# A change to a kernel

A Trainium2 kernel in raw Bass. Each change is traced through the code before it is run; then its result is given, and at the end why.

## The inputs

From the reference program:

~~~python
kernel_name = 'mk_dlrm_tower_d1_rec_r8_3235a7'
~~~

The reference program's inputs, by name, type and shape:

~~~text
r_dense_x: float32 [2048, 128]
ids: int32 [2048, 26]
tbl_0: float32 [1250, 128]
tbl_1: float32 [125000, 128]
tbl_2: float32 [1000, 128]
tbl_3: float32 [1000, 128]
tbl_4: float32 [1250, 128]
tbl_5: float32 [12500, 128]
tbl_6: float32 [12500, 128]
tbl_7: float32 [1000, 128]
tbl_8: float32 [12500, 128]
tbl_9: float32 [1000, 128]
tbl_10: float32 [1000, 128]
tbl_11: float32 [1000, 128]
tbl_12: float32 [1250, 128]
tbl_13: float32 [1250, 128]
tbl_14: float32 [12500, 128]
tbl_15: float32 [1250, 128]
tbl_16: float32 [12500, 128]
tbl_17: float32 [1250, 128]
tbl_18: float32 [1000, 128]
tbl_19: float32 [1250, 128]
tbl_20: float32 [1250, 128]
tbl_21: float32 [1000, 128]
tbl_22: float32 [1000, 128]
tbl_23: float32 [12500, 128]
tbl_24: float32 [1250, 128]
tbl_25: float32 [1000, 128]
W_top1: float32 [479, 512]
b_top1: float32 [512]
W_top2: float32 [512, 256]
b_top2: float32 [256]
W_top3: float32 [256, 1]
~~~

## The kernel

This version passes the check below.

~~~python
from contextlib import ExitStack
from itertools import product
import numpy as np
import concourse.bass as bass
from concourse import mybir
F32 = mybir.dt.float32
F32R = mybir.dt.float32r
I32 = mybir.dt.int32
ALU = mybir.AluOpType
ACT = mybir.ActivationFunctionType
P = 128
FIELDS = 26
VECS = FIELDS + 1
SLOT = 32
PER_MM = P // SLOT
QS = P // PER_MM
TILES_PER_CHUNK = 2
FGROUP = 4
LOOKED_UP = [2, 3, 7, 9, 10, 18]
GROUPS = [[0, 4, 8, 12], [1, 6, 11, 16], [13, 14, 15], [5, 17], [19, 20, 21], [22, 23, 24, 25]]
GATHERED = [f for group in GROUPS for f in group]
assert sorted(GATHERED + LOOKED_UP) == list(range(FIELDS))
BANK = 512
PAIRS = FIELDS * VECS // 2
RUNS = [[6, 7, 8, 9, 10, 12, 14, 16, 18, 20, 22, 24, 26], [1, 2, 3, 4, 5, 11, 13, 15, 17, 19, 21, 23, 25]]
RUN_PAIRS = [sum(run) for run in RUNS]
assert sorted(RUNS[0] + RUNS[1]) == list(range(1, VECS)) and all(P < n < 2 * P for n in RUN_PAIRS)
LEFT = RUN_PAIRS[1] - P
RUN_AT = [0, RUN_PAIRS[0] + max(LEFT, SLOT)]
INTER = RUN_AT[1] + RUN_PAIRS[1] - RUNS[1][-1] + SLOT
SAMPLE_STEPS = [(run[k], RUN_AT[n] + sum(run[:k])) for k in range(len(RUNS[0])) for n, run in enumerate(RUNS)]
ENDS = [1 + max(step for step, (f, at) in enumerate(SAMPLE_STEPS) if f in run and at < start + P)
        for run, start in zip(RUNS, RUN_AT)]
PAIR_STEPS = [(0, P, ENDS[0]), (RUN_AT[1], P, ENDS[1]), (P, PAIRS - 2 * P, FIELDS + 1)]
COPIED = FIELDS + 1
GRAM_M = P - SLOT + FIELDS
GRAM_Q = 8
def dlrm_tower(nc, x_cols, ids, lookup_ids, tables, w1, b1, w2, b2, w3, y):
    D, B = x_cols.shape
    T = B // P
    CHUNKS = T // TILES_PER_CHUNK
    H1, H2 = w1.shape[1], w2.shape[1]
    M1, M2 = H1 // P, H2 // P
    NCOL = TILES_PER_CHUNK * P
    SQ = TILES_PER_CHUNK * QS
    PAIR_CHUNKS = [(c, min(P, PAIRS - c)) for c in range(0, PAIRS, P)]
    assert len(PAIR_CHUNKS) == len(PAIR_STEPS)
    K1 = len(PAIR_CHUNKS) + 1
    ROWS = tables[LOOKED_UP[0]].shape[0]
    KT = -(-ROWS // P)
    KP = ROWS // KT
    assert all(tables[f].shape[0] == ROWS == KT * KP for f in LOOKED_UP)
    NL = len(LOOKED_UP)
    ONEHOTS = NL // 2
    assert NL == 2 * ONEHOTS
    x_v = x_cols.rearrange("d (t p) -> d t p", t=T)
    ids_v = ids.rearrange("(p t) f -> p t f", t=T)
    y_v = y.rearrange("(p t) o -> p (t o)", t=T)
    with ExitStack() as ctx:
        def sb(name, shape, dt=F32):
            return ctx.enter_context(nc.sbuf_tensor(name, shape, dt))
        def ps(name, shape):
            return ctx.enter_context(nc.psum_tensor(name, shape, F32))
        def sem(name):
            return ctx.enter_context(nc.semaphore(name))
        idx = [sb(f"idx{s}", [P, FIELDS], I32) for s in range(2)]
        rows = [sb(f"rows{s}", [P, len(GATHERED), D]) for s in range(2)]
        place = {f: n for n, f in enumerate(GATHERED)}
        vecs = sb("vecs", [P, TILES_PER_CHUNK, QS, PER_MM, SLOT])
        staged = [sb(f"staged{b}", [P, KT * D]) for b in range(2)]
        table_hi = sb("table_hi", [KP, NL, KT, D], F32R)
        table_lo = sb("table_lo", [KP, NL, KT, D], F32R)
        row_no_i = sb("row_no_i", [KP, KT], I32)
        row_no = sb("row_no", [KP, KT])
        ids_bc = [sb(f"ids_bc{h}", [KP, ONEHOTS, NCOL], I32) for h in range(2)]
        onehot = sb("onehot", [KP, ONEHOTS, KT, NCOL], F32R)
        gram = sb("gram", [P, FIELDS, TILES_PER_CHUNK, QS])
        inter = sb("inter", [P, TILES_PER_CHUNK, INTER])
        pairs_hi = sb("pairs_hi", [P, len(PAIR_CHUNKS), NCOL], F32R)
        pairs_lo = sb("pairs_lo", [P, len(PAIR_CHUNKS), NCOL], F32R)
        dense_next = sb("dense_next", [P, NCOL])
        dense_hi = sb("dense_hi", [P, NCOL], F32R)
        dense_lo = sb("dense_lo", [P, NCOL], F32R)
        hid1 = [sb(f"hid1_{b}", [P, NCOL]) for b in range(2)]
        hid1_hi = sb("hid1_hi", [P, M1, NCOL], F32R)
        hid1_lo = sb("hid1_lo", [P, M1, NCOL], F32R)
        hid2 = sb("hid2", [P, M2, NCOL])
        w1_hi = sb("w1_hi", [P, K1, H1], F32R)
        w1_lo = sb("w1_lo", [P, K1, H1], F32R)
        w2_hi = sb("w2_hi", [P, M1, H2], F32R)
        w2_lo = sb("w2_lo", [P, M1, H2], F32R)
        w3_sb = sb("w3_sb", [P, M2])
        b1_sb = sb("b1_sb", [P, M1])
        b2_sb = sb("b2_sb", [P, M2])
        y_sb = sb("y_sb", [P, T])
        ident = sb("ident", [P, P])
        tr_ps = [ps(f"tr_ps{b}", [P, FGROUP, P]) for b in range(2)]
        gram_ps = [ps(f"gram_ps{b}", [P, 2, BANK]) for b in range(2)]
        tower_ps = [ps(f"tower_ps{b}", [P, BANK]) for b in range(2)]
        weights_loaded = sem("weights_loaded")
        staged_loaded = [sem(f"staged_loaded{b}") for b in range(2)]
        staged_hi = sem("staged_hi")
        staged_split = sem("staged_split")
        hi_ready = sem("hi_ready")
        hid1_split = sem("hid1_split")
        row_no_done = sem("row_no_done")
        row_no_ready = sem("row_no_ready")
        ids_bc_loaded = [sem(f"ids_bc_loaded{h}") for h in range(2)]
        onehot_ready = [sem(f"onehot_ready{n}") for n in range(ONEHOTS)]
        idx_loaded = [sem(f"idx_loaded{s}") for s in range(2)]
        rows_loaded = [[sem(f"rows_loaded{s}_{g}") for g in range(len(GROUPS))] for s in range(2)]
        dense_loaded = sem("dense_loaded")
        ident_zeroed = sem("ident_zeroed")
        ident_ready = sem("ident_ready")
        pads_ready = sem("pads_ready")
        samples_up = [sem(f"samples_up{s}") for s in range(TILES_PER_CHUNK)]
        dense_ready = sem("dense_ready")
        tr_ready = sem("tr_ready")
        tr_evac = sem("tr_evac")
        gram_ready = sem("gram_ready")
        gram_evac = [sem(f"gram_evac{b}") for b in range(2)]
        tower_ready = sem("tower_ready")
        tower_evac = [sem(f"tower_evac{b}") for b in range(2)]
        y_stored = sem("y_stored")
        pool_gate = sem("pool_gate")
        pe_gate = sem("pe_gate")
        NG = len(GROUPS)
        TRS = NL + TILES_PER_CHUNK * NG
        GR = QS // GRAM_Q
        GRS = TILES_PER_CHUNK * GR
        SPLITS = 1 + len(PAIR_CHUNKS)
        def between(a, b):
            out, used = [], 0
            for n, step in enumerate(a):
                out.append(step)
                until = len(b) * (n + 1) // len(a)
                out += b[used:until]
                used = until
            return out + b[used:]
        N_P = len(PAIR_CHUNKS)
        S0, S1, S2, S3, H0 = 18, 6, 12, 26, 20
        def of(chunk, stage, *counts):
            return [(chunk, stage, *at) for at in product(*counts)]
        rows_of = lambda s: of(0, "rows", [s], range(NG))
        grams_of = lambda s: of(0, "gram", [s], range(GR))
        samples_of = lambda s: of(0, "samples", [s], range(COPIED))
        onehots_of = lambda h: of(1, "onehots", [h], range(ONEHOTS), range(KT))
        before = lambda steps: [(chunk - 1, *step) for chunk, *step in steps]
        lookups = of(1, "lookup", range(NL))
        pairs, layer1s = of(-1, "pairs", range(N_P)), of(-1, "layer1", range(M1))
        layer2s, layer3s = of(-1, "layer2", range(M2)), of(-1, "layer3", range(TILES_PER_CHUNK))
        dense_vector = of(0, "dense vector")
        START = (dense_vector
                 + between(between(before(lookups[ONEHOTS:]), rows_of(0)[:3]) + between(rows_of(0)[3:], pairs[:2]),
                           before(samples_of(1)[S2:]))
                 + between(between(grams_of(0), pairs[2:] + layer1s[:3]), onehots_of(0)[:H0]))
        ROUND = (START
                 + between(layer1s[3:] + between(rows_of(1)[:-1], layer2s), onehots_of(0)[H0:] + samples_of(0)[:S0])
                 + rows_of(1)[-1:] + layer3s + of(0, "dense")
                 + between(grams_of(1), samples_of(0)[S0:])
                 + samples_of(1)[:S1]
                 + between(lookups[:ONEHOTS], between(onehots_of(1), samples_of(1)[S1:S2])))
        own = lambda steps: [(chunk + 1, *step) for chunk, *step in steps]
        LAST = (START
                + between(layer1s[3:] + between(rows_of(1)[:-1], layer2s), samples_of(0)[:S0])
                + rows_of(1)[-1:] + layer3s + of(0, "dense")
                + between(grams_of(1), samples_of(0)[S0:])
                + of(0, "layer1 step", [N_P], range(M1))
                + samples_of(1)[:S3] + own(pairs[:1]) + samples_of(1)[S3:] + own(pairs[1:2])
                + of(0, "layer1 step", [0], range(2)) + own(pairs[2:]) + of(0, "layer1 step", [0], range(2, M1))
                + of(0, "layer1 step", range(1, N_P), range(M1)) + of(0, "layer1 sum", range(M1))
                + of(0, "layer2 step", range(M1), range(M2)) + of(0, "layer2 sum", range(M2)) + own(layer3s))
        FILL = []
        for n in range(ONEHOTS):
            FILL += of(1, "onehots", [0], [n], range(KT)) + of(1, "split", [n])
        for n in range(ONEHOTS):
            FILL += of(1, "lookup", [n]) + of(1, "onehots", [1], [n], range(KT)) + of(1, "split", [ONEHOTS + n])
        TR_USE = {tuple(at): n for n, at in enumerate(
            [at for ahead in (1, 0) for chunk, *at in ROUND if chunk == ahead and at[0] in ("lookup", "rows")])}
        assert len(TR_USE) == TRS and all(TR_USE["lookup", n] < TR_USE["rows", 0, NG - 1] for n in range(NL))
        AT_P = 0
        AT_1 = AT_P + N_P
        AT_2 = AT_1 + M1
        AT_3 = AT_2 + M2
        USES = AT_3 + 1
        assert USES % 2 == 0 and TRS % 2 == 0 and GRS % 2 == 0
        def chunks_of_w1(c, n):
            return [(w1_hi[0:n, c, :], w1_lo[0:n, c, :], w1[c * P:c * P + n, :])]
        pair_rows = [chunks_of_w1(c, size)[0] for c, (at, size) in enumerate(PAIR_CHUNKS)]
        dense_rows = (w1_hi[:, K1 - 1, :], w1_lo[:, K1 - 1, :], w1[PAIRS:PAIRS + D, :])
        LOADS = [[(table_hi[:, n].rearrange("p k d -> p (k d)"), table_lo[:, n].rearrange("p k d -> p (k d)"),
                   tables[f].rearrange("(p k) d -> p (k d)", k=KT))] for n, f in enumerate(LOOKED_UP)]
        w1_parts = pair_rows + [dense_rows]
        LOADS += [w1_parts[c:c + 2] for c in range(0, K1, 2)]
        LOADS += [[(w2_hi[:, c, :], w2_lo[:, c, :], w2[c * P:(c + 1) * P, :]) for c in range(M1)]]
        def staged_at(load):
            at = 0
            for hi, lo, src in LOADS[load]:
                rows_, cols = src.shape
                yield staged[load % 2][0:rows_, at:at + cols], hi, lo, src
                at += cols
        def staged_count(load):
            return 16 * sum(len(LOADS[n]) for n in range(load % 2, load + 1, 2))
        def gathered(g, chunks):
            return 16 * len([f for f in GROUPS[g] if f < FIELDS]) * chunks
        def transposed(s, chunks):
            return TRS * (chunks - 1) + TR_USE["rows", s, NG - 1] + 1
        def drain_bank(m):
            return gram_ps[m // 2][:, m % 2]
        def lookup_out(n):
            return tr_ps[TR_USE["lookup", n] % 2][:, 0:TILES_PER_CHUNK, :]
        block = ctx.enter_context(nc.Block())
        @block.sync
        def _(sp):
            def load_ids_bc(h, chunk):
                sp.dma_start(ids_bc[h][:], lookup_ids[h * ONEHOTS:(h + 1) * ONEHOTS, bass.ds(chunk * NCOL, NCOL)]
                             .unsqueeze(0).to_broadcast([KP, ONEHOTS, NCOL])).then_inc(ids_bc_loaded[h], 16)
            def load_next_ids_bc(h, chunk):
                sp.wait_ge(onehot_ready[ONEHOTS - 1], 2 * chunk - 1 + h)
                load_ids_bc(h, chunk)
            def load_idx(s, i):
                t = bass.ds(i * TILES_PER_CHUNK + s, 1)
                sp.dma_start(idx[s][:], ids_v[:, t, :].rearrange("p a f -> p (a f)")).then_inc(idx_loaded[s], 16)
            def load_dense(i):
                tiles = bass.ds(i * TILES_PER_CHUNK, TILES_PER_CHUNK)
                sp.dma_start(dense_next[:].rearrange("d (t p) -> d t p", t=TILES_PER_CHUNK),
                             x_v[:, tiles, :]).then_inc(dense_loaded, 16)
            def load_tiles(i):
                for s in range(TILES_PER_CHUNK):
                    sp.wait_ge(tr_ready, transposed(s, i))
                    load_idx(s, i)
                sp.wait_ge(dense_ready, i + 1)
                load_dense(i)
            load_idx(0, 0)
            load_ids_bc(0, 0)
            for n in range(len(LOADS)):
                if n >= 2:
                    sp.wait_ge(staged_split, n - 1)
                for dst, _, _, src in staged_at(n):
                    sp.dma_start(dst, src).then_inc(staged_loaded[n % 2], 16)
                if n == 1:
                    load_idx(1, 0)
                    load_dense(0)
                    load_ids_bc(1, 0)
                if n == NL:
                    load_next_ids_bc(0, 1)
            with sp.Fori(1, CHUNKS - 1) as i:
                load_next_ids_bc(1, i)
                load_tiles(i)
                load_next_ids_bc(0, i + 1)
            load_next_ids_bc(1, CHUNKS - 1)
            load_tiles(CHUNKS - 1)
            for b in range(2):
                sp.wait_ge(tower_evac[b], CHUNKS * USES // 2 + 1)
            sp.dma_start(y_v, y_sb[:]).then_inc(y_stored, 16)
            sp.wait_ge(y_stored, 16)
        @block.gpsimd
        def _(pool):
            pool.memset(ident[:], 0.0).then_inc(ident_zeroed, 1)
            pool.wait_ge(ident_zeroed, 1)
            pool.affine_select(out=ident[:], in_=ident[:], compare_op=ALU.not_equal, fill=1.0, base=0,
                               pattern=[[-1, P]], channel_multiplier=1).then_inc(ident_ready, 1)
            pool.iota(row_no_i[:], pattern=[[1, KT]], base=0, channel_multiplier=KT).then_inc(row_no_done, 1)
            def gather_tile(i, s, first=False):
                if not first:
                    pool.wait_ge(tr_ready, transposed(s, i))
                pool.wait_ge(idx_loaded[s], 16 * i + 16)
                pool.sem_inc(pool_gate)
                for g, group in enumerate(GROUPS):
                    for f in group:
                        if f < FIELDS:
                            pool.indirect_dma_start(
                                out=rows[s][:, place[f], :], out_offset=None, in_=tables[f][:, :],
                                in_offset=bass.IndirectOffsetOnAxis(ap=idx[s][:, f:f + 1], axis=0),
                            ).then_inc(rows_loaded[s][g], 16)
            for s in range(TILES_PER_CHUNK):
                gather_tile(0, s, first=True)
            with pool.Fori(1, CHUNKS) as i:
                for s in range(TILES_PER_CHUNK):
                    gather_tile(i, s)
        @block.tensor
        def _(pe):
            pe.wait_ge(ident_ready, 1)
            def look_up(i, n, first=False):
                pe.wait_ge(tr_evac, TRS * i + TR_USE["lookup", n] + 1)
                pe.wait_ge(onehot_ready[n % ONEHOTS], 2 * i + n // ONEHOTS + 1)
                if first:
                    pe.wait_ge(staged_split, n + 1)
                products = [(part, k) for part in (table_hi, table_lo) for k in range(KT)]
                for part, k in products:
                    last = nc.tensor.matmul(lookup_out(n), part[:, n, k, :], onehot[:, n % ONEHOTS, k, :],
                                            start=(part, k) == products[0], stop=(part, k) == products[-1])
                last.then_inc(tr_ready, 1)
            def transpose_rows(i, s, g):
                group = GROUPS[g]
                n = TR_USE["rows", s, g]
                pe.wait_ge(rows_loaded[s][g], gathered(g, i + 1))
                pe.wait_ge(tr_evac, TRS * i + n + 1)
                for k, f in enumerate(group):
                    last = nc.tensor.transpose(tr_ps[n % 2][:, k, :], rows[s][:, place[f], :], ident[:])
                last.then_inc(tr_ready, 1)
            def gram_products(i, s, r):
                if r == 0:
                    pe.wait_ge(tr_evac, transposed(s, i + 1) + 2)
                n = s * GR + r
                pe.wait_ge(gram_evac[n % 2], 2 * (GRS // 2 * i + n // 2 + 1))
                for k in range(GRAM_Q):
                    q = r * GRAM_Q + k
                    o = gram_ps[n % 2][0:GRAM_M, k // 4, (k % 4) * PER_MM * FIELDS:(k % 4 + 1) * PER_MM * FIELDS]
                    last = nc.tensor.matmul(o, vecs[:, s, q, :, :].rearrange("p j f -> p (j f)")[:, 0:GRAM_M],
                                            vecs[:, s, q, :, 1:VECS], start=True, stop=True)
                last.then_inc(gram_ready, 1)
            def tower_bank(i, n):
                pe.wait_ge(tower_evac[n % 2], USES // 2 * i + n // 2 + 1)
                return tower_ps[n % 2]
            def tower_evacuated(i, n):
                for b in range(2):
                    pe.wait_ge(tower_evac[b], USES // 2 * i + (n + 1 - b) // 2 + 1)
            def pairs_up(i, c):
                at, size, done = PAIR_STEPS[c]
                for up in samples_up:
                    pe.wait_ge(up, COPIED * i + done + 2)
                o = tower_bank(i, AT_P + c)
                for s in range(TILES_PER_CHUNK):
                    last = nc.tensor.transpose(o[0:size, s * P:(s + 1) * P], inter[:, s, at:at + size], ident[:])
                last.then_inc(tower_ready, 1)
            def products(out, w_hi, w_lo, x_hi, x_lo, first, last):
                nc.tensor.matmul(out, w_hi, x_hi, start=first, stop=False)
                nc.tensor.matmul(out, w_hi, x_lo, start=False, stop=False)
                return nc.tensor.matmul(out, w_lo, x_hi, start=False, stop=last)
            def layer1_step(out, c, m):
                size = PAIR_CHUNKS[c][1] if c < N_P else D
                w_hi, w_lo = (w[0:size, c, m * P:(m + 1) * P] for w in (w1_hi, w1_lo))
                x_hi, x_lo = ((pairs_hi[0:size, c, :], pairs_lo[0:size, c, :]) if c < N_P
                              else (dense_hi[:], dense_lo[:]))
                return products(out, w_hi, w_lo, x_hi, x_lo, c == N_P, c == N_P - 1)
            def layer1(i, m):
                if m == 0:
                    pe.wait_ge(dense_ready, i + 2)
                    tower_evacuated(i, AT_1)
                o = tower_bank(i, AT_1 + m)[:, 0:NCOL]
                for c in [N_P] + list(range(N_P)):
                    last = layer1_step(o, c, m)
                last.then_inc(tower_ready, 1)
            def layer2_step(out, c, m):
                w_hi, w_lo = (w[:, c, m * P:(m + 1) * P] for w in (w2_hi, w2_lo))
                return products(out, w_hi, w_lo, hid1_hi[:, c, :], hid1_lo[:, c, :], c == 0, c == M1 - 1)
            def layer2(i, m):
                if m == 0:
                    pe.wait_ge(hid1_split, M1 * (i + 1) + 2)
                o = tower_bank(i, AT_2 + m)[:, 0:NCOL]
                for c in range(M1):
                    last = layer2_step(o, c, m)
                last.then_inc(tower_ready, 1)
            def drain_layer1(i, c, m):
                if m == 0 and c == N_P:
                    pe.wait_ge(dense_ready, i + 2)
                    for b in range(2):
                        pe.wait_ge(gram_evac[b], 2 * (GRS // 2 * (i + 1) + 1))
                elif m == 0:
                    n = AT_P + c
                    pe.wait_ge(tower_evac[n % 2], USES // 2 * i + n // 2 + 2)
                last = layer1_step(drain_bank(m)[:, 0:NCOL], c, m)
                if c == N_P - 1:
                    last.then_inc(tower_ready, 1)
            def drain_layer2(i, c, m):
                if m == 0:
                    pe.wait_ge(hid1_split, M1 * i + c + 3)
                last = layer2_step(tower_ps[(AT_2 + m) % 2][:, 0:NCOL], c, m)
                if c == M1 - 1:
                    last.then_inc(tower_ready, 1)
            def layer3(i, s):
                if s == 0:
                    tower_evacuated(i, AT_3)
                o = tower_bank(i, AT_3)
                for c in range(M2):
                    last = nc.tensor.matmul(o[:, s:s + 1], hid2[:, c, s * P:(s + 1) * P], w3_sb[:, c:c + 1],
                                            start=c == 0, stop=c == M2 - 1)
                if s == TILES_PER_CHUNK - 1:
                    last.then_inc(tower_ready, 1)
            stages = {"rows": transpose_rows, "gram": gram_products, "pairs": pairs_up,
                      "layer1": layer1, "layer2": layer2, "layer3": layer3,
                      "layer1 step": drain_layer1, "layer2 step": drain_layer2}
            def take_round(i, chunks, first=False, steps=ROUND):
                for chunk, stage, *at in steps:
                    if chunk in chunks:
                        if stage == "lookup":
                            look_up(i + chunk, *at, first)
                        elif stage in stages:
                            stages[stage](i + chunk, *at)
            take_round(-1, [1], first=True, steps=FILL)
            take_round(0, [0, 1], first=True)
            pe.wait_ge(staged_split, len(LOADS))
            pe.wait_ge(weights_loaded, 16 * 3)
            with pe.Fori(1, CHUNKS - 1) as i:
                take_round(i, [-1, 0, 1])
            take_round(CHUNKS - 1, [-1, 0], steps=LAST)
        def evacuate(eng, copy, quads, relu=None, make_onehots=None, subtract=None):
            act_too = subtract is None
            def split_load(load):
                parts = list(staged_at(load))
                if act_too:
                    eng.wait_ge(staged_loaded[load % 2], staged_count(load))
                    for whole, hi, lo, _ in parts:
                        last = copy(hi, whole)
                    last.then_inc(staged_hi, 1)
                else:
                    eng.wait_ge(staged_hi, load + 1)
                    for whole, hi, lo, _ in parts:
                        last = subtract(lo, whole, hi)
                    last.then_inc(staged_split, 1)
            def evac_lookup(i, n):
                if act_too:
                    eng.wait_ge(tr_ready, TRS * i + TR_USE["lookup", n] + 1)
                    out = vecs[:, :, :, :, LOOKED_UP[n]].rearrange("p s q j -> p s j q")
                    src = lookup_out(n).rearrange("p s (j q) -> p s j q", j=PER_MM)
                    copy(out, src).then_inc(tr_evac, 1)
            def evac_rows(i, s, g):
                if not act_too:
                    return
                group = GROUPS[g]
                n = TR_USE["rows", s, g]
                step = group[1] - group[0]
                eng.wait_ge(tr_ready, TRS * i + n + 1)
                out = vecs[:, s, :, :, group[0]:group[-1] + 1:step].rearrange("p q j f -> p f j q")
                src = tr_ps[n % 2][:, 0:len(group), :].rearrange("p f (j q) -> p f j q", j=PER_MM)
                copy(out, src).then_inc(tr_evac, 1)
            def evac_gram(i, s, r, first_round):
                n = s * GR + r
                eng.wait_ge(gram_ready, GRS * i + n + 1)
                if r == 0 and not first_round:
                    eng.wait_ge(samples_up[s], COPIED * i + 2)
                for j in quads:
                    quad = slice(j * SLOT, min((j + 1) * SLOT, GRAM_M))
                    src = gram_ps[n % 2][quad, :, 0:4 * PER_MM * FIELDS].rearrange(
                        "p b (k j f) -> p b k j f", k=4, j=PER_MM)[:, :, :, j, :]
                    out = gram[quad, :, s, r * GRAM_Q:(r + 1) * GRAM_Q].rearrange("p f (b k) -> p b k f", b=2)
                    last = copy(out, src)
                last.then_inc(gram_evac[n % 2], 1)
            def samples(i, s, step):
                if step == 0:
                    for b in range(2):
                        eng.wait_ge(gram_evac[b], 2 * (GRS // 2 * i + (s + 1) * GR // 2 + 1))
                if step == FIELDS:
                    eng.wait_ge(samples_up[s], COPIED * i + step + 2)
                    made = nc.vector.tensor_copy(inter[:, s, RUN_PAIRS[0]:RUN_PAIRS[0] + LEFT],
                                                 inter[:, s, RUN_AT[1] + P:RUN_AT[1] + P + LEFT])
                else:
                    eng.wait_ge(samples_up[s], COPIED * i + step + 1)
                    f, at = SAMPLE_STEPS[step]
                    made = nc.vector.transpose(inter[:, s, at:at + SLOT], gram[:, f - 1, s, :])
                made.then_inc(samples_up[s], 1)
            def dense_vector(i):
                if act_too:
                    eng.wait_ge(dense_loaded, 16 * (i + 1))
                    copy(vecs[:, :, :, :, FIELDS].rearrange("p s q j -> p s j q"),
                         dense_next[:].rearrange("p (s j q) -> p s j q", s=TILES_PER_CHUNK, j=PER_MM))
            def keep_dense(i):
                if act_too:
                    copy(dense_hi[:], dense_next[:]).then_inc(hi_ready, 1)
                else:
                    eng.wait_ge(hi_ready, SPLITS * i + 1)
                    subtract(dense_lo[:], dense_next[:], dense_hi[:]).then_inc(dense_ready, 1)
            def evac_tower(i, stage, at):
                stage, *draining = stage.split()
                if "step" in draining:
                    return
                n = {"pairs": AT_P, "layer1": AT_1, "layer2": AT_2, "layer3": AT_3}[stage] + at
                o = drain_bank(at) if stage == "layer1" and draining else tower_ps[n % 2]
                if stage == "pairs":
                    size = PAIR_CHUNKS[at][1]
                    src = o[0:size, 0:NCOL]
                    hi, lo = (part[0:size, at, :] for part in (pairs_hi, pairs_lo))
                    if act_too:
                        eng.wait_ge(tower_ready, USES * i + n + 1)
                        copy(hi, src).then_inc(hi_ready, 1)
                    else:
                        eng.wait_ge(hi_ready, SPLITS * i + at + 2)
                        subtract(lo, src, hi).then_inc(tower_evac[n % 2], 1)
                    return
                if stage == "layer1":
                    bias = b1_sb[:, at:at + 1]
                    if act_too:
                        eng.wait_ge(tower_ready, USES * i + n + 1)
                        relu(hid1_hi[:, at, :], o[:, 0:NCOL], bias)
                        eng.wait_ge(hid1_split, M1 * i + at + 1)
                        relu(hid1[at % 2][:], o[:, 0:NCOL], bias).then_inc(tower_evac[n % 2], 1)
                    else:
                        eng.wait_ge(tower_evac[n % 2], USES // 2 * i + n // 2 + 2)
                        subtract(hid1_lo[:, at, :], hid1[at % 2][:], hid1_hi[:, at, :]).then_inc(hid1_split, 1)
                    return
                if not act_too:
                    return
                if stage == "layer2":
                    eng.wait_ge(tower_ready, USES * i + n + 1)
                    relu(hid2[:, at, :], o[:, 0:NCOL], b2_sb[:, at:at + 1]).then_inc(tower_evac[n % 2], 1)
                elif at == TILES_PER_CHUNK - 1:
                    eng.wait_ge(tower_ready, USES * i + AT_3 + 1)
                    copy(y_sb[:, bass.ds(i * TILES_PER_CHUNK, TILES_PER_CHUNK)],
                         tower_ps[AT_3 % 2][:, 0:TILES_PER_CHUNK]).then_inc(tower_evac[AT_3 % 2], 1)
            def take_round(i, chunks, first=False, steps=ROUND):
                weights = iter(range(NL, len(LOADS)) if first else [])
                for chunk, stage, *at in steps:
                    if chunk not in chunks:
                        continue
                    if stage == "rows":
                        evac_rows(i, *at)
                    elif stage == "gram":
                        evac_gram(i, *at, first)
                        if (load := next(weights, None)) is not None:
                            split_load(load)
                    elif stage == "split":
                        split_load(*at)
                    elif stage == "dense vector":
                        dense_vector(i)
                    elif stage == "dense":
                        keep_dense(i)
                    elif stage == "lookup":
                        evac_lookup(i + chunk, *at)
                    elif stage not in ("samples", "onehots"):
                        evac_tower(i + chunk, stage, at[0])
                    elif not act_too:
                        {"samples": samples, "onehots": make_onehots}[stage](i + chunk, *at)
            if act_too:
                for _ in range(2):
                    eng.sem_inc(tr_evac)
                for b in range(2):
                    eng.sem_inc(tower_evac[b])
            else:
                for s in range(TILES_PER_CHUNK):
                    for _ in range(2):
                        eng.sem_inc(samples_up[s])
                for _ in range(2):
                    eng.sem_inc(hid1_split)
                eng.sem_inc(dense_ready)
            for b in range(2):
                eng.sem_inc(gram_evac[b])
            take_round(-1, [1], steps=FILL)
            eng.wait_ge(pads_ready, 3)
            eng.wait_ge(weights_loaded, 16 * 3)
            take_round(0, [0, 1], first=True)
            with eng.Fori(1, CHUNKS - 1) as i:
                take_round(i, [-1, 0, 1])
            take_round(CHUNKS - 1, [-1, 0], steps=LAST)
        @block.vector
        def _(dve):
            def copy(o, a):
                return nc.vector.tensor_copy(o, a)
            for s in range(TILES_PER_CHUNK):
                nc.vector.memset(vecs[:, s, :, :, VECS:SLOT], 0.0).then_inc(pads_ready, 1)
            dve.wait_ge(pads_ready, TILES_PER_CHUNK)
            nc.vector.memset(gram[P - SLOT:P, :, :, :], 0.0).then_inc(pads_ready, 1)
            dve.wait_ge(row_no_done, 1)
            nc.vector.tensor_copy(row_no[:], row_no_i[:]).then_inc(row_no_ready, 1)
            dve.wait_ge(row_no_ready, 1)
            def make_onehots(i, h, o, k):
                if h == 1 and k == 0:
                    dve.wait_ge(tr_ready, TRS * i + TR_USE["lookup", o] + 1)
                if o == 0 and k == 0:
                    dve.wait_ge(ids_bc_loaded[h], 16 * (i + 1))
                made = nc.vector.tensor_scalar(onehot[:, o, k, :], ids_bc[h][:, o, :], row_no[:, k:k + 1], None,
                                               ALU.is_equal)
                if k == KT - 1:
                    made.then_inc(onehot_ready[o], 1)
            def subtract(o, a, b):
                return nc.vector.tensor_tensor(o, a, b.bitcast(F32), ALU.subtract)
            evacuate(dve, copy, [0], make_onehots=make_onehots, subtract=subtract)
        @block.scalar
        def _(act):
            with nc.allow_non_contiguous_dma(reason="biases and W_top3 one value per partition"):
                act.dma_start(w3_sb[:], w3.rearrange("(c p) o -> p (c o)", p=P)).then_inc(weights_loaded, 16)
                act.dma_start(b1_sb[:], b1.rearrange("(c p) -> p c", p=P)).then_inc(weights_loaded, 16)
                act.dma_start(b2_sb[:], b2.rearrange("(c p) -> p c", p=P)).then_inc(weights_loaded, 16)
            def copy(o, a):
                return nc.scalar.activation(o, a, ACT.Copy)
            def relu(o, a, bias):
                return nc.scalar.activation(o, a, ACT.Relu, bias=bias)
            evacuate(act, copy, [1, 2, 3], relu=relu)
def kernel(**inputs):
    import numpy as _np
    import concourse.bacc as _bacc
    from concourse import mybir as _mybir
    from concourse.bass_utils import run_bass_kernel_spmd as _run
    nc = _bacc.Bacc("TRN2", target_bir_lowering=False, num_devices=1)
    arrays, aps = {}, {}
    for name, a in inputs.items():
        a = _np.ascontiguousarray(a)
        arrays[f"in_{name}"] = a
        aps[name] = nc.dram_tensor(f"in_{name}", a.shape, _mybir.dt.from_np(a.dtype), kind="ExternalInput").ap()
    order = _np.ascontiguousarray(inputs["ids"]).reshape(P, -1, FIELDS)[:, :, LOOKED_UP].transpose(2, 1, 0)
    arrays["in_lookup_ids"] = _np.ascontiguousarray(order).reshape(len(LOOKED_UP), -1)
    lookup_ids = nc.dram_tensor("in_lookup_ids", arrays["in_lookup_ids"].shape, _mybir.dt.int32, kind="ExternalInput").ap()
    x = _np.ascontiguousarray(inputs["r_dense_x"]).reshape(P, -1, inputs["r_dense_x"].shape[1]).transpose(2, 1, 0)
    arrays["in_x_cols"] = _np.ascontiguousarray(x).reshape(x.shape[0], -1)
    x_cols = nc.dram_tensor("in_x_cols", arrays["in_x_cols"].shape, _mybir.dt.float32, kind="ExternalInput").ap()
    first_row = [a * FIELDS - a * (a - 1) // 2 for a in range(VECS)]
    runs = [[first_row[a] + f - a - 1 for f in run for a in range(f)] for run in RUNS]
    rows = runs[0][:P] + runs[1][:P] + runs[0][P:] + runs[1][P:]
    rows += range(PAIRS, PAIRS + P)
    arrays["in_W_top1"] = _np.ascontiguousarray(inputs["W_top1"])[rows]
    y = nc.dram_tensor("out_y", (inputs["ids"].shape[0], 1), _mybir.dt.float32, kind="ExternalOutput").ap()
    dlrm_tower(nc, x_cols, aps["ids"], lookup_ids, [aps[f"tbl_{f}"] for f in range(FIELDS)],
               aps["W_top1"], aps["b_top1"], aps["W_top2"], aps["b_top2"], aps["W_top3"], y)
    return _run(nc, [arrays], core_ids=[0]).results[0]["out_y"]
~~~

## The check

Each version is built for the chip and then run in the instruction-level simulator with its race detector on. The run must end, and the outputs must be finite and agree with the reference within bounds. A version can fail by a data race, a semaphore race, a deadlock, NaN or inf, wrong values, a read of memory that it has not written, or a refusal by the build. The simulator fills memory that was never written with NaN and refuses most reads of bytes that still belong to an earlier tile.

## Change 1, to the kernel above

~~~diff
--- before.py
+++ after.py
@@ -138,7 +138,7 @@
                 used = until
             return out + b[used:]
         N_P = len(PAIR_CHUNKS)
-        S0, S1, S2, S3, H0 = 18, 6, 12, 26, 20
+        S0, S1, S2, S3, H0 = 18, 6, 12, 20, 20
         def of(chunk, stage, *counts):
             return [(chunk, stage, *at) for at in product(*counts)]
         rows_of = lambda s: of(0, "rows", [s], range(NG))
~~~

### Trace

1. The diff has one hunk with one constant: `S3` goes from 26 to 20, and `S0, S1, S2, H0` keep 18, 6, 12, 20. `S3` appears only in `LAST`: `samples_of(1)[:S3] + own(pairs[:1]) + samples_of(1)[S3:] + own(pairs[1:2])`. Touched are the order of Vector work in the last chunk, `inter[:, 1]`, `pairs_hi`/`pairs_lo` slot 0, and the semaphores `samples_up[1]`, `tower_ready`, `hi_ready`, `tower_evac`. No shape, buffer size or operand changes.

2. Is every sample step still issued once? `samples_of(1)` has `COPIED` = 27 entries, steps 0 to 26. The old split was 26 + 1 and the new one is 20 + 7. Both slices use the same constant, so nothing is dropped or doubled.

3. How does each engine see the new order? In the tensor engine's `take_round`, "samples" is not in `stages`, so its list is unchanged. The scalar engine has `act_too` true and skips samples, so it is unchanged too. Only the Vector stream moves: steps 0..19 of sample tile 1, then `evac_tower(i, "pairs", 0)`, then steps 20..26, then pairs 1.

4. What does pairs 0 need? `pairs_up` waits for both `samples_up` at `COPIED * i + done + 2`, with `done = ENDS[0]`. `SAMPLE_STEPS` interleaves the runs, so step = 2k + n. Run 0 is 6,7,8,9,10,12,14,16,18,20,22,24,26, with starts 0, 6, 13, 21, 30, 40, 52, 66, 82, 100, 120, 142, 166. The last start under `start + P` = 128 is 120 at k = 10, which is step 20. So `ENDS[0]` = 21.

5. The other ends: run 1 starts are 0, 1, 3, 6, 10, 15, 26, 39, 54, 71, 90, 111, 134 relative to `RUN_AT[1]` = 192 + 32 = 224. The last under 128 is 111 at k = 11, step 23, so `ENDS[1]` = 24. The third pair step needs 27. With the old split of 26, both 21 and 24 were met before the first own pairs step, which agrees with the passing kernel.

6. What does `samples_up[1]` hold when Vector reaches own pairs 0? It is seeded with 2 and gains one per step, 27 per chunk. With i = `CHUNKS - 1`, after steps 0..19 it holds 27i + 2 + 20 = 27i + 22. The tensor engine waits for 27i + 21 + 2 = 27i + 23. It is one short, and only Vector's step 20 supplies it.

7. Does Vector block before step 20? For pairs, the Vector branch is `eng.wait_ge(hi_ready, SPLITS * i + at + 2)`, here 4i + 2. `hi_ready` gains 4 per chunk: one in `keep_dense` and three from pairs. By this point all earlier chunks gave 4i (the previous chunk's pairs run in `START`), and `keep_dense(i)` made 4i + 1. The next increment is the scalar engine's `copy(hi, src).then_inc(hi_ready, 1)` for this very pairs 0.

8. Can the scalar engine supply it? It first waits `tower_ready` at `USES * i + n + 1` with n = 0. That increment comes from the last transpose of `pairs_up(i, 0)`, sitting behind the unmet wait of step 6. Before it, the tensor engine's `layer1 step` with c = `N_P` gives no `tower_ready`, since only c == `N_P - 1` increments.

9. Could Vector run step 20 ahead of the blocked wait? The Trainium skill states the VectorE queue is strict FIFO, and the wait precedes step 20 in that stream. The cycle stands: Vector on `hi_ready`, scalar on `tower_ready`, tensor on `samples_up[1]`, Vector again. No other engine increments these three.

10. Do earlier rounds hide or precede it? `FILL`, `START` and `ROUND` do not use `S3`, so the first and middle trips have unchanged counts. `LAST` is traced unconditionally after the loop. No new access or unordered pair appears.

11. Weighing: the only fault is the three-engine cycle in the last round, certain on every schedule because the counts are fixed at 27i + 22 against 27i + 23. The forecast is a hang before `y` is stored.

Verdict before the run: it deadlocks (chance of passing: 2 in 100).

### Result

The version deadlocked.

~~~text
DeadlockException: Deadlock detected!
simulate(): machine quiescent with 29 timeline(s) still parked — deadlock:
  core 0 I-146: parked on SemWait { wait: SyncWait { sync_type: semaphore, id: 141, ant_name: Some("tower_evac0"), wait_mode: sem_ge_imm, wait_value: Some(41), wait_reg: None }, receive_overhead_ns: 0 }
  core 0 I-1512: parked on SemWait { wait: SyncWait { sync_type: semaphore, id: 133, ant_name: Some("samples_up1"), wait_mode: sem_ge_imm, wait_value: Some(212), wait_reg: None }, receive_overhead_ns: 12 }
  core 0 I-2368: parked on SemWait { wait: SyncWait { sync_type: semaphore, id: 105, ant_name: Some("hi_ready"), wait_mode: sem_ge_imm, wait_value: Some(30), wait_reg: None }, receive_overhead_ns: 7 }
[cut]
~~~

## Trying a fix

Step 6 found this fault: with i = 7 its 27i + 23 is the message's `samples_up1` wait for 212, and step 7's 4i + 2 is the `hi_ready` wait for 30. A repair must issue sample step 20 before own pairs 0, so `S3` must reach `ENDS[0]`.

~~~diff
--- before.py
+++ after.py
@@ -139,5 +139,5 @@
             return out + b[used:]
         N_P = len(PAIR_CHUNKS)
-        S0, S1, S2, S3, H0 = 18, 6, 12, 20, 20
+        S0, S1, S2, S3, H0 = 18, 6, 12, 21, 20
         def of(chunk, stage, *counts):
             return [(chunk, stage, *at) for at in product(*counts)]
~~~

With 21 steps issued, `samples_up[1]` stands at 189 + 2 + 21 = 212, so the transposes run and the scalar copy raises `hi_ready` to 30. Steps 21 to 26 then follow the subtract; they write `inter` from column 142 upward, clear of the 0 to 127 that pairs 0 reads. Pairs 1 still follows all 27 steps. The remaining risk is a second fault hidden by the hang; none appears in the unchanged streams. Chance of passing: 95 in 100.

The patched version passed the check.

The run confirms that one more sample step ahead of own pairs 0 frees the last chunk, and that no second fault lay behind the hang in the simulator; the patched version was not run on a chip. The patch cures the fault and adds no more order than needed, since 21 is the smallest `S3` that meets the count. It gives up one of the six places by which the change moved own pairs 0 forward.

## Why change 1 failed

The rule is the code's: `PAIR_STEPS` gives each pair step its `done` count, and that many sample steps must stand ahead of it in Vector's stream. `LAST` keeps the rule for own pairs 0 only through `S3`. Before the change 26 steps stood ahead, five more than needed. A chip would hang too, since the Trainium skill gives VectorE a strict FIFO queue and names unsatisfiable waits as a cause of hangs; not run there.

The trace in hindsight. Steps 4, 6 and 7 decided it, and they hold: `ENDS[0]` = 21, then the count held one short of the count wanted, with Vector parked on `hi_ready`.

The scalar wait on `tower_ready` in step 8 follows from the printed code; no line of the message shown names it.

To carry over. When a change moves a consumer earlier in one engine's in-order stream, compare the producer's steps still issued ahead of it with the count another engine waits for; here at least 21 sample steps of tile 1 had to precede own pairs 0.
